# A change to a kernel

A Trainium2 kernel in raw Bass. Each change is traced through the code before it is run; then its result is given, and at the end why.

## The inputs

From the reference program:

~~~python
kernel_name = 'mk_gnn_preln_d4_gnn_r32_ba7d56'
~~~

The reference program's inputs, by name, type and shape:

~~~text
x: float32 [3125, 64]
src: int32 [53125]
dst: int32 [53125]
edge_attr_3: float32 [53125, 3]
edge_attr_64: float32 [53125, 64]
edge_weight: float32 [53125]
L0_gnn_W_self: float32 [64, 64]
L0_gnn_b_self: float32 [64]
L0_gnn_W_neigh: float32 [64, 64]
L0_gnn_b_neigh: float32 [64]
L1_gnn_Wd1: float32 [3, 64]
L1_gnn_bd1: float32 [64]
L1_gnn_g1: float32 [64]
L1_gnn_b1: float32 [64]
L1_gnn_Wd2: float32 [64, 64]
L1_gnn_bd2: float32 [64]
L1_gnn_g2: float32 [64]
L1_gnn_b2: float32 [64]
L1_gnn_W1: float32 [64, 64]
L1_gnn_W2: float32 [64, 64]
L1_gnn_W3: float32 [64, 64]
L2_gnn_u: float32 [16, 64]
L2_gnn_W1: float32 [128, 64]
L2_gnn_b1: float32 [64]
L2_gnn_g1: float32 [64]
L2_gnn_be1: float32 [64]
L2_gnn_W2: float32 [128, 64]
L2_gnn_b2: float32 [64]
L2_gnn_g2: float32 [64]
L2_gnn_be2: float32 [64]
~~~

## The kernel

This version passes the check below. Parts that the changes do not touch are left out, as marked.

~~~python
import numpy as np
import concourse.bass as bass
from concourse import mybir
from contextlib import ExitStack
F32 = mybir.dt.float32
BF16 = mybir.dt.bfloat16
F32R = mybir.dt.float32r
I32 = mybir.dt.int32
U8 = mybir.dt.uint8
U16 = mybir.dt.uint16
U32 = mybir.dt.uint32
ALU = mybir.AluOpType
ACT = mybir.ActivationFunctionType
AX = mybir.AxisListType.X
N, D, E = 3125, 64, 53125
CH = 512
J = CH // 128
HALF = -(-E // (2 * CH)) * CH
NCH = HALF // CH
NIT = NCH // 2
B0 = E - HALF
OVER = HALF - B0
LASTA = CH - OVER
NB = -(-N // 128)
NBP = NB + 1
NPAIR = NBP // 2
NLAST = N - (NB - 1) * 128
PARTS = {"a": slice(0, 16), "b": slice(16, NB)}
PAIRS = {"a": range(0, 8), "b": range(8, NPAIR)}
NQ = NIT // 2
NROW = 2 * NCH
# ... lines 32 to 38 stand in the diff
NW = NBP * D
NV = NB * D
NSCRATCH = 13504
HR, HC = 125, E // 125
HSTEP = 2 * 8
HPRE = HC - NIT * HSTEP
BIG = 1e30
EPS = 1e-5
def build(nc, T, out):
    ctx = ExitStack()
    with ctx:
        def sb(name, shape, dt=F32):
            return ctx.enter_context(nc.sbuf_tensor(name, shape, dt))
        sems = {}
        def S(name, slot=None):
            key = name if slot is None else f"{name} [{slot}]"
            if key not in sems:
                sems[key] = ctx.enter_context(nc.semaphore(key.replace(" ", "_").strip("]").replace("[", "")))
            return sems[key]
        ring_unit = {
# ... lines 59 to 62 left out
            "L2 scan stored": 16, "d stored": 16, "in transposed": 1,  "logits made": 1, "m carried": 1,
            "m evacuated": 1, "m scanned": 1, "m transposed": 1, "neg made": 1,
            "out transposed": 1,
            "s scanned": 1, "scan stored": 16, "scanned": 1,
# ... lines 67 to 70 left out
        def n_chunks(before, n, each=1):
            return past(n + before * NIT, each)
# ... lines 73 to 82 left out
        def after(layer, m):
            some = MULTIPLIED[layer] + [NCH]
            return range(some[m] + 1, some[m + 1])
# ... lines 86 to 89 left out
        def n_scanned(layer, n):
            return n_chunks(layer, n)
# ... lines 92 to 97 left out
        stages = {
# ... lines 99 to 109 left out
            "DVE": ("x cleared", "consts cleared", "h0 made", "src converted", "indices made", "keep rows made", "weights ready", "first onehots made",
# ... lines 111 to 113 left out
                "L2 merged a", "L2 merged b", "node bn mean part made", "node bn var part made",
                "node bn ready", "h3 made a", "h3 made b", "h3 split", "x4 made a", "x4 made b"),
        }
        def stage(name):
            engine = next(e for e in stages if name in stages[e])
            return S(f"{engine} stages"), stages[engine].index(name) + 1
# ... lines 120 to 128 left out
        segs = [dram("scan0", (2 * HALF, D)), dram("scan1", (2 * HALF, 3 * D)),
                dram("scan2", (2 * HALF, D)), dram("scan3", (2 * HALF, D))]
        d_dram = dram("d_mlp", (128, HALF))
        src_row = nc.dram_tensor("src_row", (2, HALF), U16, kind="Internal").ap()
        quarter_dram = nc.dram_tensor("src_quarter", (2, NCH, 3, CH), U8, kind="Internal").ap()
        keep_dram = nc.dram_tensor("keep_rows", (2, HALF), U8, kind="Internal").ap()
# ... lines 135 to 137 left out
        keep_r = rounded_over("rounded_keep", [128, HALF // 4])
        keep = sb("keep", [128, HALF], U8)
        rounded = rounded_over("rounded", [128, 2 * NU * 2 * CH + 2 * NW])
        arena = sb("arena", [128, HALF])
# ... lines 142 to 152 left out
        upper = sb("upper", [128, 128])
        both = sb("both", [128, 128])
        small = sb("small", [128, 8, 32])
# ... lines 156 to 168 left out
        stats = brow_full[:, :, :].rearrange("p r d -> p (r d)")[:, 0:NCH * 6]
# ... lines 170 to 174 left out
        ea3 = sb("ea3", [128, NCH, X3])
# ... lines 176 to 186 left out
        def take(start, whole=arena):
# ... lines 188 to 221 left out
        parts = {2: [kept(NW).rearrange("p (b d) -> p b d", d=D) for _ in range(2)],
                 3: [exact(NW).rearrange("p (b d) -> p b d", d=D) for _ in range(2)]}
# ... lines 224 to 229 left out
        agg = a(NB * 3 * D)
        assert rounded.shape[1] <= NSCRATCH + NB * 3 * D
        h = a(NW).rearrange("p (b d) -> p b d", d=D)
        tmp = a(NW).rearrange("p (b d) -> p b d", d=D)
# ... lines 234 to 255 left out
        def halves_of(arr, w=1):
            return bass.AP(tensor=arr.tensor, offset=0, ap=[[B0 * w, 2], [1, HALF * w]])
# ... lines 258 to 267 left out
        def scans_stored(engine, layer):
            for k in range(4 if layer == 2 else 2):
                if layer == 2:
                    engine.wait_ge(S("L2 scan stored", k), past(NIT // 2, 16))
                else:
                    engine.wait_ge(S("scan stored", k), n_scan_stored(layer, NIT))
# ... lines 274 to 276 left out
        def _(sp):
            def load_by_row(dst, src, done, w=1):
                for hf in range(2):
                    sp.dma_start(dst[hf * NCH:(hf + 1) * NCH, :],
                                 bass.AP(tensor=src.tensor, offset=hf * B0 * w, ap=[[CH * w, NCH], [1, CH * w]])) \
                        .then_inc(S(done), 16)
            for name, unit in ring_unit.items():
                for k in range(4 if name == "L2 scan stored" else 2):
# ... lines 285 to 294 left out
            for hf in range(2):
                sp.dma_start(dst_rows[hf * NCH:hf * NCH + 1, 1:CH + 1], T["dst"][hf * B0:hf * B0 + CH].unsqueeze(0)) \
                    .then_inc(S("dst rows loaded"), 16)
                sp.dma_start(dst_rows[hf * NCH + 1:(hf + 1) * NCH, :],
                             bass.AP(tensor=T["dst"].tensor, offset=hf * B0 + CH - 1,
                                     ap=[[CH, NCH - 1], [1, CH + 1]])).then_inc(S("dst rows loaded"), 16)
            sp.dma_start(dst_pm[0:HR, :], T["dst"].rearrange("(p t) -> p t", p=HR)).then_inc(S("dst by row loaded"), 16)
            sp.wait_ge(*stage("consts cleared"))
            def load_blocks(done, matrices):
                for sl in halves:
                    for slot, m in matrices:
                        sp.dma_start(W[sl, slot, sl], m).then_inc(S(done), 16)
# ... lines 307 to 321 left out
            for n, b in enumerate((T["L0_gnn_b_self"], T["L0_gnn_b_neigh"])):
# ... lines 323 to 327 left out
            def load_keep():
                for first, end, done in ((0, NFIRST * CH, "first keep loaded"), (NFIRST * CH, HALF, "keep loaded")):
                    for hf in range(2):
                        sp.dma_start(keep[halves[hf], first:end], keep_dram[hf, first:end].partition_broadcast(64)) \
                            .then_inc(S(done), 16)
# ... lines 333 to 341 left out
            with sp.Fori(0, NIT) as i:
# ... lines 343 to 367 left out
            def l1_body(i, first=False, more=True):
                for k in range(2):
                    if more:
# ... lines 371 to 377 left out
            with sp.Fori(1, NIT - 1) as i:
                l1_body(i)
            l1_body(NIT - 1, more=False)
            l1_store(NIT - 1, 1)
# ... lines 382 to 385 left out
            def load_rows(layer, m):
                if m >= 2:
                    sp.wait_ge(S(f"L{layer} DVE onehots made"), (m - 1) * len(DVE_U[layer]))
                    if ACT_U[layer]:
                        sp.wait_ge(S(f"L{layer} distances made"), (m - 1) * len(ACT_U[layer]))
                c = MULTIPLIED[layer][m]
                for hf in range(2):
                    sp.dma_start(rowb[m % 2][:, hf * CH:(hf + 1) * CH],
                                 src_row[hf, c * CH:(c + 1) * CH].partition_broadcast(128)) \
                        .then_inc(S(f"L{layer} rows loaded", m % 2), 16)
            def load_quarters(layer, m):
                if m >= 2:
                    sp.wait_ge(S(f"L{layer} quarters picked", 1), m - 1)
                for hf in range(2):
                    sp.dma_start(quarter[m % 2][halves[hf], :, :],
                                 quarter_dram[hf, MULTIPLIED[layer][m]].partition_broadcast(64)) \
                        .then_inc(S(f"L{layer} quarters loaded", m % 2), 16)
# ... lines 403 to 408 left out
                                 .rearrange("(p j) d -> p j d", j=J)).then_inc(S("ea loaded", c % 2), 16)
            for m in range(2):
                load_rows(2, m)
                load_quarters(2, m)
            for c in range(2):
                load_ea(c)
            for c in range(NCH):
                m = MULTIPLIED[2].index(c) if c in MULTIPLIED[2] else None
                if m is not None and m + 2 < len(MULTIPLIED[2]):
                    load_rows(2, m + 2)
                if c + 2 < NCH:
                    load_ea(c + 2)
                if c - 1 in MULTIPLIED[2] and MULTIPLIED[2].index(c - 1) + 2 < len(MULTIPLIED[2]):
# ... lines 422 to 427 stand in the diff
                    sp.wait_ge(S("evacuated", k), n_evacuated(2, i + 1))
                    sp.dma_start(scan_rows(2, i, k), ostage2[slot].rearrange("p h j d -> p h (j d)")) \
# ... lines 430 to 438 stand in the diff
                m = MULTIPLIED[3].index(c) if c in MULTIPLIED[3] else None
                if m is not None and m + 3 < len(MULTIPLIED[3]):
                    load_rows(3, m + 3)
                store_scan(3, c // 2, c % 2)
                if m is not None and m + 2 < len(MULTIPLIED[3]):
                    load_quarters(3, m + 2)
            sp.wait_ge(*stage("L2 merged b"))
            tail_row(3, D)
            r = PARTS["a"]
            sp.wait_ge(*stage("x4 made a"))
            sp.dma_start(out[0:r.stop * 128, :].rearrange("(b p) d -> p b d", p=128), x[:, r, :]) \
                .then_inc(S("out stored"), 16)
            sp.wait_ge(*stage("x4 made b"))
# ... lines 452 to 456 left out
        def _(pool):
            pool.memset(ident[:, :], 0.0).then_inc(S("consts begun"), 1)
            pool.memset(upper[:, :], 1.0).then_inc(S("consts begun"), 1)
# ... lines 460 to 464 left out
            pool.affine_select(out=upper[:, :], in_=upper[:, :], compare_op=ALU.is_ge, fill=0.0, base=0,
                               pattern=[[1, 128]], channel_multiplier=-1).then_inc(S("ident made"), 1)
            for n, name in enumerate(("L1_gnn_bd1", "L1_gnn_g1", "L1_gnn_b1", "L1_gnn_bd2", "L1_gnn_g2", "L1_gnn_b2",
# ... lines 468 to 473 left out
            def gather_chunk(layer, k, i, out, done):
                for j in range(J):
                    for hf in range(2):
                        pool.indirect_dma_start(
                            out=out[:, j, hf, :], out_offset=None, in_=tab[layer],
                            in_offset=bass.IndirectOffsetOnAxis(
                                ap=idx[:, j, hf * NCH + 2 * i + k:hf * NCH + 2 * i + k + 1].bitcast(U32), axis=0)) \
                            .then_inc(done, 16)
# ... lines 482 to 489 left out
            def wide_gathers():
                for i in range(NIT):
# ... lines 492 to 494 left out
            def last_rows(layer, width):
# ... lines 496 to 503 left out
                for part, r in PARTS.items():
                    for b in range(r.start, r.stop):
                        pool.indirect_dma_start(
                            out=agg[:, b * width:(b + 1) * width], out_offset=None, in_=segs[layer],
# ... lines 508 to 519 left out
            for g, c in enumerate(FETCHED[2]):
# ... lines 521 to 526 left out
            for g, c in enumerate(FETCHED[3]):
# ... lines 528 to 532 left out
        def _(pe):
            def to_channels(src, made, done, part=None, b=0):
# ... lines 535 to 538 left out
                last.then_inc(stage_of(done), 1)
            def linear(rhs, b, done, part=None):
# ... lines 541 to 543 left out
                last.then_inc(stage_of(done), 1)
            def rows_transposed(rows, n, bank, done):
# ... lines 546 to 548 left out
                last.then_inc(stage_of(done), 1)
# ... lines 550 to 562 left out
            pe.wait_ge(*stage("first onehots made"))
# ... lines 564 to 595 left out
            def l0_in(i, k):
                pe.wait_ge(S("L0 msg made", k), past(i + 1))
                pe.wait_ge(S("scanned", 1 - k), n_scanned(0, i + k))
# ... lines 599 to 601 left out
            def l0_out(i, k):
                pe.wait_ge(S("scanned", k), n_scanned(0, i + 1))
# ... lines 604 to 607 left out
            def l0_hist(i):
                pe.wait_ge(S("onehots made"), i + 1)
# ... lines 610 to 614 left out
            def l0_body(i, first=False, more=True):
                g = events(i, first)
                if more:
# ... lines 618 to 624 left out
                if more:
# ... lines 626 to 638 left out
                if more:
# ... lines 640 to 646 left out
            for i in range(1, NIT - 1):
                l0_body(i)
            l0_body(NIT - 1, more=False)
            l0_out(NIT - 1, 1)
            pe.wait_ge(*stage("counts copied"))
            nc.tensor.matmul(P[:, 7, 64:64 + NB], upper[:, :], small[:, 0, 0:NB], start=True, stop=True)
            nc.tensor.matmul(P[:, 7, 96:96 + NB], ones[:, :], small[:, 0, 0:NB], start=True, stop=True) \
                .then_inc(stage_of("prefix made"), 1)
            mlp2_products()
            pe.wait_ge(S("norms2 made"), past(NIT))
            for k in range(2):
                pe.wait_ge(S("gelu made"), past(events(NIT) + k))
                norm_transpose(1, k)
            pe.wait_ge(*stage("span parts made"))
            nc.tensor.matmul(P[:, 7, 128:130], ones[:, :], small[:, 7, 0:2], start=True, stop=True) \
                .then_inc(stage_of("span parts summed"), 1)
            pe.wait_ge(*stage("rows indexed"))
            pe.wait_ge(S("gelu made"), past(events(NIT) + 2))
# ... lines 665 to 681 left out
            def l1_out_m(i, k):
                pe.wait_ge(S("m scanned", k), past(i + 1))
# ... lines 684 to 687 left out
            def l1_out(i, k):
                pe.wait_ge(S("scanned", k), n_scanned(1, i + 1))
                pe.wait_ge(S("evacuated", 1 - k), n_evacuated(1, i + k))
                for n, run in enumerate((srun[k], orun[k])):
# ... lines 692 to 712 left out
            with pe.Fori(1, NIT) as i:
                l1_body(i)
            l1_out(NIT - 1, 1)
            pe.wait_ge(S("evacuated", 1), n_evacuated(1, NIT))
# ... lines 717 to 721 left out
            def multiply(layer, m, hf, bank):
                if m:
                    pe.wait_ge(S(f"L{layer} first quarter copied", hf), m)
                    pe.wait_ge(S(f"L{layer} quarters picked", hf), m)
                for u in range(NU):
                    if u in ACT_U[layer]:
                        pe.wait_ge(S(f"L{layer} ACT onehots made"), m * len(ACT_U[layer]) + ACT_U[layer].index(u) + 1)
                    else:
                        pe.wait_ge(S(f"L{layer} DVE onehots made"), m * len(DVE_U[layer]) + DVE_U[layer].index(u) + 1)
                    for t in range(2):
                        b = 4 * u + 2 * t
                        for n in range(len(parts[layer]) if b < NB else 0):
                            last = nc.tensor.matmul(P[:, bank + t, :],
                                                    parts[layer][n][:, b:b + 2, :].rearrange("p b d -> p (b d)"),
                                                    tile(layer, m, u)[:, hf * CH:(hf + 1) * CH],
                                                    start=(u == 0 and n == 0), stop=(b + 4 >= NB and n == len(parts[layer]) - 1))
                    if hf == 1:
                        last.then_inc(S(f"L{layer} onehots used"), 1)
                if hf == 0:
                    last.then_inc(S(f"L{layer} first half multiplied"), 1)
# ... lines 742 to 749 left out
            def l2_chunk(c):
                k = c % 2
                if c + 1 < NCH:
# ... lines 753 to 766 left out
            for m, c in enumerate(MULTIPLIED[2]):
                multiply(2, m, 0, 4)
# ... lines 769 to 771 left out
                multiply(2, m, 1, 6)
                for other in after(2, m):
                    l2_chunk(other)
            def combine(tag):
                for n, name in enumerate(("mean", "var")):
# ... lines 777 to 780 left out
            with pe.Fori(0, NIT) as i:
                for k in range(2):
                    pe.wait_ge(S("scanned", k), n_scanned(2, i + 1))
# ... lines 784 to 787 left out
            pe.wait_ge(S("evacuated", 0), n_evacuated(2, NIT))
            pe.wait_ge(S("evacuated", 1), n_evacuated(2, NIT))
# ... lines 790 to 793 left out
            for part, banks in (("a", (0, 1)), ("b", (2, 3))):
                to_channels(tmp, f"L2 merged {part}", f"agg2 transposed {part}", part)
                pe.wait_ge(*stage(f"agg2T copied {part}"))
                for q in banks:
                    w = min(512, NPAIR * 128 - q * 512)
                    last = nc.tensor.matmul(P[:, 4 + q, 0:w], W[:, W2B, :], agg[:, q * 512:q * 512 + w],
# ... lines 800 to 803 left out
            for part in PARTS:
                pe.wait_ge(*stage(f"z activated {part}"))
                for q in PAIRS[part]:
                    last = nc.tensor.transpose(PF[:, q * 128:(q + 1) * 128], agg[:, q * 128:(q + 1) * 128],
                                               ident[:, :])
                last.then_inc(stage_of(f"z transposed {part}"), 1)
            def l3_out(i, k):
                pe.wait_ge(S("scanned", k), n_scanned(3, i + 1))
                pe.wait_ge(S("evacuated", k), n_evacuated(3, i))
                for j in range(J):
                    last = nc.tensor.transpose(P[:, 6 + k, j * 128:(j + 1) * 128], scanb[k][:, j::J], ident[:, :])
                last.then_inc(S("out transposed", k), 1)
            def l3_in(c):
                g = FETCHED[3].index(c)
                pe.wait_ge(S("gathered", g % 4), n_gathered(3, g // 4 + 1))
                if g >= 2:
                    before = FETCHED[3][g - 2]
                    pe.wait_ge(S("scanned", before % 2), n_scanned(3, before // 2 + 1))
                for j in range(J):
# ... lines 823 to 839 stand in the diff
                act.wait_ge(*stage(need))
                nc.scalar.activation(dst, src, ACT.Copy, scale=scale).then_inc(stage_of(done), 1)
            def evacuate(layer, i, k, bank):
                act.wait_ge(S("out transposed", k), n_out_transposed(layer, i + 1))
                act.wait_ge(S("scan stored", k), n_scan_stored(layer, i))
                nc.scalar.activation(ostage[k][:, :, :, :].rearrange("p h j d -> p j h d"),
                                     P[:, bank, :].rearrange("p (j h d) -> p j h d", h=2, d=D), ACT.Copy) \
                    .then_inc(S("evacuated", k), 1)
            copy(wgt[:, :, :].rearrange("p j r -> p (j r)"), P[:, 1, 0:J * NROW],
                 "edge weights transposed", "edge weights copied")
            act.wait_ge(*stage("edge attrs transposed"))
            for n in range(NX // 4):
                last = nc.scalar.activation(
# ... lines 853 to 880 left out
            def l0_body(i, n, slot, first=False, more=True):
                g = events(i, first)
                if more:
                    x3_copy(i + 1)
                gelu1(0, g + 1)
                if more:
                    squares(0, i + 1)
                gelu1(1, g + 2)
                if not first:
                    evacuate(0, i - 1, 1, 6)
                    second_gelus(n, slot, g + 3)
                if more:
                    squares(1, i)
                evacuate(0, i, 0, 6)
# ... lines 895 to 901 left out
            l0_body(NIT - 1, NQ - 1, 0, more=False)
            evacuate(0, NIT - 1, 1, 6)
            squares(1, NIT - 1)
            second_gelus(NQ - 1, 1, events(NIT) + 1)
            def copy_channels(dst, need, done, part):
                c = slice(PAIRS[part].start * 128, PAIRS[part].stop * 128)
                copy(dst[:, c], PF[:, c], f"{need} {part}", f"{done} {part}")
            def copy_nodes(dst, bank, need, done, part, scale=1.0):
                r = PARTS[part]
                copy(dst[:, r, :], PF[:, bank * 512:bank * 512 + NV].rearrange("p (b d) -> p b d", d=D)[:, r, :],
                     f"{need} {part}", f"{done} {part}", scale=scale)
# ... lines 913 to 936 left out
            def l1_negate(i, k):
                act.wait_ge(S("m scanned", k), past(i))
                nc.scalar.activation(neg[k], keep[:, at(i, k)], ACT.Copy, scale=BIG, bias=-BIG) \
                    .then_inc(S("neg made", k), 1)
            def l1_body(i, first=False, more=True):
                for k in range(2):
# ... lines 943 to 947 left out
                    before = (i, 0) if k == 1 else (i - 1, 1)
                    if k == 1 or not first:
                        l1_evacuate_m(*before)
                    if k == 0:
                        l1_negate(i, 1)
                    elif more:
# ... lines 954 to 956 left out
                    if k == 1 or not first:
                        l1_evacuate(*before)
            l1_negate(0, 0)
            l1_body(0, first=True)
            with act.Fori(1, NIT - 1) as i:
                l1_body(i)
            l1_body(NIT - 1, more=False)
            l1_evacuate_m(NIT - 1, 1)
            l1_evacuate(NIT - 1, 1)
# ... lines 966 to 970 left out
            def distances_and_onehots(layer, m):
                made = m * len(ACT_U[layer])
                temps = distance[layer]
                act.wait_ge(S(f"L{layer} rows loaded", m % 2), 32 * (m // 2 + 1))
                def distances(n):
                    if made + n >= len(temps):
                        act.wait_ge(S(f"L{layer} ACT onehots made"), made + n - len(temps) + 1)
                    nc.scalar.activation(temps[(made + n) % len(temps)], rowb[m % 2], ACT.Abs,
                                         bias=rowcol[:, 1, ACT_U[layer][n]:ACT_U[layer][n] + 1]).then_inc(S(f"L{layer} distances made"), 1)
                for n in range(len(temps) - 1):
                    distances(n)
                for n, u in enumerate(ACT_U[layer]):
                    if n + len(temps) - 1 < len(ACT_U[layer]):
                        distances(n + len(temps) - 1)
                    act.wait_ge(S(f"L{layer} distances made"), made + n + 1)
                    if n_used(layer, m, u):
                        act.wait_ge(S(f"L{layer} onehots used"), n_used(layer, m, u))
                    nc.scalar.activation(tile(layer, m, u), temps[(made + n) % len(temps)], ACT.Relu, scale=-1.0, bias=1.0) \
                        .then_inc(S(f"L{layer} ACT onehots made"), 1)
            def first_quarter(layer, m, hf, bank):
                if hf == 0:
                    act.wait_ge(S(f"L{layer} first half multiplied"), m + 1)
                else:
                    act.wait_ge(S(f"L{layer} onehots used"), (m + 1) * NU)
                nc.scalar.activation(rows[m % 2][halves[hf], :], P[0:64, bank, :], ACT.Copy) \
                    .then_inc(S(f"L{layer} first quarter copied", hf), 1)
# ... lines 997 to 1001 left out
            def l2_chunk(c):
                i, k = c // 2, c % 2
                if c + 1 < NCH:
# ... lines 1005 to 1009 left out
                nc.scalar.activation(arena[:, at(i, k)], P[:, 2 + k, :], ACT.Identity, bias=cols[:, LB1:LB1 + 1]) \
                    .then_inc(S("hidden made", k), 1)
            distances_and_onehots(2, 0)
            copy_eaT(0)
            for m, c in enumerate(MULTIPLIED[2]):
                if m >= 2:
                    act.wait_ge(S("rows added"), m - 1)
                first_quarter(2, m, 0, 4)
# ... lines 1018 to 1020 left out
                if m + 1 < len(MULTIPLIED[2]):
                    distances_and_onehots(2, m + 1)
                first_quarter(2, m, 1, 6)
                for other in after(2, m):
                    l2_chunk(other)
            def activate(m):
                pair_m = arena[:, bass.ds(m * (2 * CH), 2 * CH)]
                nc.scalar.activation(pair_m, pair_m, ACT.Silu, bias=bn[:, 6:7], scale=bn[:, 5:6]) \
                    .then_inc(S("edges activated"), 1)
            def l2_evacuate(n, slot):
                i, k = n * 2 + slot // 2, slot % 2
                act.wait_ge(S("out transposed", k), n_out_transposed(2, i + 1))
                act.wait_ge(S("L2 scan stored", slot), past(n, 16))
                nc.scalar.activation(ostage2[slot].rearrange("p h j d -> p j h d"),
                                     P[:, k, :].rearrange("p (j h d) -> p j h d", h=2, d=D), ACT.Copy) \
                    .then_inc(S("evacuated", k), 1)
            def l2_body(n, more=True):
                for slot in range(4):
                    if more and slot % 2 == 0:
                        activate(n * 2 + 2 + slot // 2)
                    l2_evacuate(n, slot)
            act.wait_ge(*stage("edge bn ready"))
            activate(0)
            activate(1)
# ... lines 1045 to 1052 stand in the diff
            act.wait_ge(*stage("node bn ready"))
            for part in PARTS:
                c = slice(PAIRS[part].start * 128, PAIRS[part].stop * 128)
                nc.scalar.activation(agg[:, c], tabs[:, 0:NPAIR, :].rearrange("p b d -> p (b d)")[:, c],
# ... lines 1057 to 1075 stand in the diff
            steps = [0]
            def step(ins):
                steps[0] += 1
                ins.then_inc(S("dve step"), 1)
                dve.wait_ge(S("dve step"), steps[0])
            def bc(colmat, r=slice(0, NB)):
                return colmat[:, r].unsqueeze(2).to_broadcast([128, r.stop - r.start, D])
            def rsqrt(n, step, tuned=False):
                arg, res, t = (rs[:, m, n] for m in range(3))
                magic, first = (0x5f1ffff9, (0.703952253, 2.38924456)) if tuned else (0x5f3759df, (0.5, 3.0))
                step(v.tensor_scalar(t.bitcast(I32), arg.bitcast(I32), 1, None, ALU.arith_shift_right))
                step(v.tensor_scalar(res.bitcast(I32), t.bitcast(I32), -1.0, float(magic), ALU.mult, ALU.add))
                for c, m in (first, *[(0.5, 3.0)] * (1 if tuned else 2)):
                    step(v.scalar_tensor_tensor(t, res, -c, arg, ALU.mult, ALU.mult))
                    step(v.tensor_tensor(t, t, res, ALU.mult))
                    step(v.scalar_tensor_tensor(res, t, c * m, res, ALU.add, ALU.mult))
            def layernorm_relu(dst, done, r=slice(0, NB)):
                xs, xc, hs = x[:, r, :], tmp[:, r, :], dst[:, r, :]
                s1, s2 = small[:, 1, r], small[:, 2, r]
                step(v.reduce_sum(s1, xs, axis=AX))
                step(v.tensor_scalar(s1, s1, 1.0 / D, None, ALU.mult))
                step(v.tensor_tensor(xc, xs, bc(small[:, 1, :], r), ALU.subtract))
# ... lines 1098 to 1102 left out
                dve.sem_inc(stage_of(done), 1)
# ... lines 1104 to 1127 left out
            for m, s in ((Wd1[:, :, :], small[0:X3 + 1, 3, 0:2 * J]),
                         (brow[:, :, :], small[0:BROWS, 5, 0:2 * J]),
                         (W[:, WD2, :].rearrange("p (a d) -> p a d", d=D), small[:, 4, 0:2])):
# ... lines 1131 to 1151 left out
            def onehots(first, n):
# ... lines 1153 to 1157 left out
            onehots(slice(0, HPRE), HPRE).then_inc(stage_of("first onehots made"), 1)
# ... lines 1159 to 1199 left out
            def l0_scan(i, k):
                dve.wait_ge(S("in transposed", k), n_in_transposed(0, i + 1))
                dve.wait_ge(S("scanned", 1 - k), n_scanned(0, i + k))
                dve.wait_ge(S("out transposed", k), n_out_transposed(0, i))
                v.tensor_tensor_scan(scanb[k][:, :], keep[:, at(i, k)], P[:, 5, :],
                                     scanb[1 - k][:, CH - 1:CH], ALU.mult, ALU.add).then_inc(S("scanned", k), 1)
            def count(i):
                dve.wait_ge(S("hist added"), past(i))
                onehots(bass.ds(i * HSTEP + HPRE, HSTEP), HSTEP).then_inc(S("onehots made"), 1)
            def l0_body(n, m, first=False, more=True):
                i = n * 2 + m
                if not more:
# ... lines 1212 to 1216 left out
                if more:
# ... lines 1218 to 1233 left out
            l0_body(NQ - 1, 1, more=False)
            cnt, pre, tot, incl, end, ge = (small[:, n, 0:NB] for n in range(6))
            dve.wait_ge(S("hist added"), past(NIT))
# ... lines 1237 to 1252 left out
            norms(1, NIT - 1)
            for n, key in ((0, end), (1, pre)):
# ... lines 1255 to 1257 left out
                step(v.reduce_sum(small[:, 7, n:n + 1], incl, axis=AX))
# ... lines 1259 to 1267 left out
            for hf, (ne, nn) in zip(halves, ((B0, (NPAIR - 1) * 128 + NLAST), (HALF, (NPAIR - 1) * 128))):
# ... lines 1269 to 1280 left out
            aggs = agg[:, 0:NV].rearrange("p (b d) -> p b d", d=D)
            def merge_sum(layer, factor, done=None, then=None):
                spanf = small[:, 6, 0:NB]
# ... lines 1284 to 1288 left out
                for part, r in PARTS.items():
# ... lines 1290 to 1292 left out
                    if done:
                        dve.sem_inc(stage_of(f"{done} {part}"), 1)
# ... lines 1295 to 1304 left out
            with dve.Fori(0, NIT) as i:
                for k in range(2):
# ... lines 1307 to 1310 left out
                    dve.wait_ge(S("m scanned", 1 - k), past(i + k))
# ... lines 1312 to 1317 left out
                    v.tensor_tensor_scan(mrun[k][:, 1:CH + 1], neg[k], soft[k][:, CH:2 * CH], mrun[k][:, 0:1],
                                         ALU.add, ALU.max).then_inc(S("m scanned", k), 1)
                    dve.wait_ge(S("m scanned", k), past(i + 1))
# ... lines 1321 to 1330 left out
                    dve.wait_ge(S("scanned", 1 - k), n_scanned(1, i + k))
                    v.tensor_tensor_scan(srun[k], damp, num, srun[1 - k][:, CH - 1:CH],
                                         ALU.mult, ALU.add).then_inc(S("s scanned", k), 1)
                    dve.wait_ge(S("eu made", k), past(i + 1))
                    dve.wait_ge(S("s scanned", k), past(i + 1))
                    v.tensor_tensor_scan(orun[k], damp, val[k], orun[1 - k][:, CH - 1:CH],
                                         ALU.mult, ALU.add).then_inc(S("scanned", k), 1)
# ... lines 1338 to 1355 left out
            step(v.reciprocal(so[:, 0, :], so[:, 0, :]))
            step(v.tensor_tensor(span_max, so[:, 1, :], so[:, 0, :], ALU.mult))
            step(v.tensor_tensor(tmp[:, 0:NB, :], span_max.unsqueeze(1).to_broadcast([128, NB, D]), bc(span[:, :]),
                                 ALU.mult))
            step(v.tensor_tensor(x[:, 0:NB, :], x[:, 0:NB, :], tmp[:, 0:NB, :], ALU.add))
            g = agg.rearrange("p (b d) -> p b d", d=3 * D)
            sB, oB = g[:, :, D:2 * D], g[:, :, 2 * D:3 * D]
            for part, r in PARTS.items():
                dve.wait_ge(S(f"last rows {part}"), n_last_rows(1, part))
                step(v.reciprocal(sB[:, r, :], sB[:, r, :]))
                step(v.tensor_tensor(oB[:, r, :], oB[:, r, :], sB[:, r, :], ALU.mult))
                step(v.tensor_tensor(oB[:, r, :], oB[:, r, :], bc(solo[:, :], r), ALU.mult))
                step(v.tensor_tensor(x[:, r, :], x[:, r, :], oB[:, r, :], ALU.add))
                layernorm_relu(h, f"h2 made {part}", r)
            def split_table(layer, table, done):
                blocks = slice(0, table.shape[1])
                upper = agg[:, 0:NW].rearrange("p (b d) -> p b d", d=D)
                if table.shape[1] < NBP:
                    step(v.memset(upper[:, NB:NBP, :], 0.0))
                    step(v.memset(tmp[:, NB:NBP, :], 0.0))
                step(v.tensor_scalar(upper[:, blocks, :].bitcast(I32), table.bitcast(I32), -4096, None, ALU.bitwise_and))
                step(v.tensor_tensor(tmp[:, blocks, :], table, upper[:, blocks, :], ALU.subtract))
                step(v.tensor_copy(parts[layer][0], upper))
                step(v.tensor_copy(parts[layer][1], tmp))
                dve.sem_inc(stage_of(done), 1)
            def make_onehots(layer, m, blocks):
                dve.wait_ge(S(f"L{layer} rows loaded", m % 2), 32 * (m // 2 + 1))
                for u in blocks:
# ... lines 1384 to 1390 stand in the diff
                dve.wait_ge(S(f"L{layer} first quarter copied", hf), m + 1)
                for q in range(1, 4):
                    picked = v.copy_predicated(rows[m % 2][halves[hf], :], quarter[m % 2][halves[hf], q - 1, :],
                                               P[halves[q % 2], bank + q // 2, :])
                    if q < 3:
                        step(picked)
                picked.then_inc(S(f"L{layer} quarters picked", hf), 1)
            def edge_stats(c):
                i, k = c // 2, c % 2
                dve.wait_ge(S("hidden made", k), past(i + 1))
                if c in MULTIPLIED[2]:
                    m = MULTIPLIED[2].index(c)
                    dve.wait_ge(S("L2 quarters picked", 1), m + 1)
                    v.scalar_tensor_tensor(arena[:, at(i, k)], arena[:, at(i, k)], 0.0, rows[m % 2], ALU.add, ALU.add) \
                        .then_inc(S("rows added"), 1)
                    dve.wait_ge(S("rows added"), m + 1)
                v.bn_stats(stats[:, c * 6:(c + 1) * 6], arena[:, at(i, k)]).then_inc(S("stats made"), 1)
            dve.wait_ge(*stage("w1a copied b"))
            split_table(2, tabs[:, 0:NB, 0:D], "w1a split")
            make_onehots(2, 0, DVE_U[2])
            for m, c in enumerate(MULTIPLIED[2]):
                more = m + 1 < len(MULTIPLIED[2])
                pick(2, m, 0, 4)
                if m == 0:
                    edge_stats(0)
                if more:
                    make_onehots(2, m + 1, DVE_U[2][:3])
                pick(2, m, 1, 6)
                edge_stats(c)
                if more:
                    make_onehots(2, m + 1, DVE_U[2][3:])
                for other in after(2, m):
                    edge_stats(other)
            dve.wait_ge(S("stats made"), NCH)
            step(v.bn_stats(stats[0:64, (NCH - 1) * 6:NCH * 6], arena[0:64, (NCH - 1) * CH:(NCH - 1) * CH + LASTA]))
# ... lines 1426 to 1440 left out
                step(v.tensor_tensor(bn[:, 5:6], rs[:, 1, 0:1], cols[:, gcol:gcol + 1], ALU.mult))
                step(v.tensor_tensor(bn[:, 7:8], bn[:, 5:6], bn[:, 4:5], ALU.mult))
                step(v.tensor_tensor(bn[:, 6:7], cols[:, bcol:bcol + 1], bn[:, 7:8], ALU.subtract))
                dve.sem_inc(stage_of(f"{tag} ready"), 1)
            batchnorm("edge bn", 0, LG1, LBE1)
            step(v.memset(scanb[1][:, CH - 1:CH], 0.0))
            dve.wait_ge(S("first keep loaded"), 64)
            dve.wait_ge(S("keep loaded"), 64)
            with dve.Fori(0, NIT) as i:
                for k in range(2):
                    if k == 0:
                        dve.wait_ge(S("edges activated"), i + 1)
                    dve.wait_ge(S("scanned", 1 - k), n_scanned(2, i + k))
# ... lines 1454 to 1459 stand in the diff
            for n in range(3):
                step(v.bn_stats(stats[:, n * 6:(n + 1) * 6], z[:, n * 512:(n + 1) * 512]))
            step(v.bn_stats(stats[0:64, 18:24], z[0:64, 1536:1536 + NLAST]))
            step(v.bn_aggr(bn[0:64, 0:2], stats[0:64, 0:24]))
            step(v.bn_aggr(bn[64:128, 0:2], stats[64:128, 0:18]))
            batchnorm("node bn", 1, LG2, LBE2)
            step(v.memset(h[:, NB:NBP, :], 0.0))
            for part, r in PARTS.items():
                dve.wait_ge(*stage(f"z transposed {part}"))
                add_to_x(0, r)
                layernorm_relu(h, f"h3 made {part}", r)
            split_table(3, h, "h3 split")
            step(v.memset(scanb[1][:, CH - 1:CH], 0.0))
            def l3_scan(c):
                i, k = c // 2, c % 2
                if c in MULTIPLIED[3]:
                    m = MULTIPLIED[3].index(c)
                    dve.wait_ge(S("L3 quarters picked", 1), m + 1)
                    made = rows[m % 2]
                else:
                    g = FETCHED[3].index(c)
                    dve.wait_ge(S("in transposed", g % 2), n_in_transposed(3, g // 2 + 1))
                    made = P[:, 4 + g % 2, :]
                dve.wait_ge(S("scanned", 1 - k), n_scanned(3, i + k))
# ... lines 1484 to 1502 stand in the diff
            merge_sum(3, degpos[:, :], then=finish)
        for names in stages.values():
            got = [n for n in counted if n in names]
            assert got == list(names), [(a, b) for a, b in zip(got + [None] * 9, names) if a != b][:3]
def kernel(**inputs):
    import concourse.bacc as bacc
    from concourse.bass_utils import run_bass_kernel_spmd as run
    nc = bacc.Bacc("TRN2", target_bir_lowering=False, num_devices=1)
    arrays, args = {}, {}
    for name, value in inputs.items():
        value = np.ascontiguousarray(value)
        arrays[f"in_{name}"] = value
        args[name] = nc.dram_tensor(f"in_{name}", value.shape, mybir.dt.from_np(value.dtype),
# ... lines 1516 to 1519 left out
~~~

## The check

Each version is built for the chip and then run in the instruction-level simulator with its race detector on. The run must end, and the outputs must be finite and agree with the reference within bounds. A version can fail by a data race, a semaphore race, a deadlock, NaN or inf, wrong values, a read of memory that it has not written, or a refusal by the build. The simulator fills memory that was never written with NaN and refuses most reads of bytes that still belong to an earlier tile.

## Change 1, to the kernel above

~~~diff
--- before.py
+++ after.py
@@ -32,7 +32,7 @@
 NX = 3 * J
 NFIRST = 4
 NU = -(-NB // 4)
-MULTIPLIED = {2: [c for c in range(NCH) if c % 13 in (1, 3, 6, 8, 11)], 3: [c for c in range(NCH) if c % 5 in (1, 3)]}
+MULTIPLIED = {2: [c for c in range(NCH) if c % 13 in (1, 3, 6, 8, 11)], 3: [c for c in range(NCH) if c % 12 in (0, 2, 5, 7, 9)]}
 FETCHED = {layer: [c for c in range(NCH) if c not in some] for layer, some in MULTIPLIED.items()}
 ACT_U = {2: (2, 5), 3: (1, 4)}
 DVE_U = {layer: tuple(u for u in range(NU) if u not in some) for layer, some in ACT_U.items()}
@@ -422,6 +422,10 @@
                     load_quarters(2, MULTIPLIED[2].index(c - 1) + 2)
             sp.wait_ge(S("L2 onehots used"), len(MULTIPLIED[2]) * NU)
             load_keep()
+            sp.wait_ge(S("L2 quarters picked", 1), len(MULTIPLIED[2]))
+            for m in range(2):
+                load_rows(3, m)
+                load_quarters(3, m)
             with sp.Fori(0, NIT // 2) as n:
                 for slot in range(4):
                     i, k = n * 2 + slot // 2, slot % 2
@@ -430,9 +434,6 @@
                         .then_inc(S("L2 scan stored", slot), 16)
             sp.wait_ge(*stage("L1 tail merged"))
             tail_row(2, D)
-            for m in range(2):
-                load_rows(3, m)
-                load_quarters(3, m)
             node_table(3, "h3 made", h)
             load_rows(3, 2)
             for c in range(NCH):
@@ -823,17 +824,17 @@
                     last = nc.tensor.transpose(P[:, 4 + g % 2, j::J], pair(g % 2, g // 2 % 2, j), ident[:, :])
                 last.then_inc(S("in transposed", g % 2), 1)
             pe.wait_ge(*stage("h3 split"))
+            multiply(3, 0, 0, 0)
+            multiply(3, 0, 1, 2)
             for m, c in enumerate(MULTIPLIED[3]):
-                multiply(3, m, 0, 0)
-                if m == 0:
-                    l3_in(0)
-                for before in range(MULTIPLIED[3][m - 1] if m else 0, c):
-                    l3_out(before // 2, before % 2)
-                multiply(3, m, 1, 2)
+                if m + 1 < len(MULTIPLIED[3]):
+                    multiply(3, m + 1, 0, 0)
                 for other in after(3, m):
                     l3_in(other)
-            for c in range(MULTIPLIED[3][-1], NCH):
-                l3_out(c // 2, c % 2)
+                if m + 1 < len(MULTIPLIED[3]):
+                    multiply(3, m + 1, 1, 2)
+                for done in (c, *after(3, m)):
+                    l3_out(done // 2, done % 2)
         @block.scalar
         def _(act):
             def copy(dst, src, need, done, scale=1.0):
@@ -1045,8 +1046,10 @@
             with act.Fori(0, NIT // 2 - 1) as n:
                 l2_body(n)
             l2_body(NIT // 2 - 1, more=False)
+            distances_and_onehots(3, 0)
             for part in PARTS:
                 copy_channels(agg, "agg2 transposed", "agg2T copied", part)
+            act.wait_ge(S("L3 ACT onehots made"), len(ACT_U[3]))
             act.wait_ge(*stage("z made b"))
             nc.scalar.activation(tabs[:, 0:NPAIR, :].rearrange("p b d -> p (b d)"), PF[:, 2048:2048 + NPAIR * 128],
                                  ACT.Identity, bias=cols[:, LB2:LB2 + 1]).then_inc(stage_of("z copied"), 1)
@@ -1057,19 +1060,20 @@
                                      ACT.Silu, bias=bn[:, 6:7], scale=bn[:, 5:6]) \
                     .then_inc(stage_of(f"z activated {part}"), 1)
             act.wait_ge(*stage("z activated b"))
-            distances_and_onehots(3, 0)
-            for m, c in enumerate(MULTIPLIED[3]):
-                if m >= 2:
-                    before = MULTIPLIED[3][m - 2]
-                    act.wait_ge(S("scanned", before % 2), n_scanned(3, before // 2 + 1))
-                first_quarter(3, m, 0, 0)
-                for before in range(MULTIPLIED[3][m - 1] if m else 0, c):
-                    evacuate(3, before // 2, before % 2, 6 + before % 2)
-                if m + 1 < len(MULTIPLIED[3]):
-                    distances_and_onehots(3, m + 1)
-                first_quarter(3, m, 1, 2)
-            for c in range(MULTIPLIED[3][-1], NCH):
-                evacuate(3, c // 2, c % 2, 6 + c % 2)
+            act.wait_ge(*stage("z transposed b"))
+            distances_and_onehots(3, 1)
+            for m, c in enumerate([None] + MULTIPLIED[3]):
+                if m < len(MULTIPLIED[3]):
+                    if m >= 2:
+                        before = MULTIPLIED[3][m - 2]
+                        act.wait_ge(S("scanned", before % 2), n_scanned(3, before // 2 + 1))
+                    first_quarter(3, m, 0, 0)
+                    if 0 < m < len(MULTIPLIED[3]) - 1:
+                        distances_and_onehots(3, m + 1)
+                    first_quarter(3, m, 1, 2)
+                if m:
+                    for done in (c, *after(3, m - 1)):
+                        evacuate(3, done // 2, done % 2, 6 + done % 2)
         @block.vector
         def _(dve):
             v = nc.vector
@@ -1384,7 +1388,7 @@
                     if n_used(layer, m, u):
                         dve.wait_ge(S(f"L{layer} onehots used"), n_used(layer, m, u))
                     v.tensor_scalar(tile(layer, m, u), rowb[m % 2], rowcol[:, 0, u:u + 1], None, ALU.is_equal, ALU.add,
-                                    accum_out=small[:, 6, u:u + 1]) \
+                                    accum_out=small[:, 6, NB + u:NB + u + 1]) \
                         .then_inc(S(f"L{layer} DVE onehots made"), 1)
             def pick(layer, m, hf, bank):
                 dve.wait_ge(S(f"L{layer} quarters loaded", m % 2), 32 * (m // 2 + 1))
@@ -1454,6 +1458,9 @@
                     dve.wait_ge(S("out transposed", k), n_out_transposed(2, i))
                     v.tensor_tensor_scan(scanb[k][:, :], keep[:, at(i, k)], arena[:, at(i, k)],
                                          scanb[1 - k][:, CH - 1:CH], ALU.mult, ALU.add).then_inc(S("scanned", k), 1)
+            for k in range(2):
+                dve.wait_ge(S("scanned", k), n_scanned(2, NIT))
+            make_onehots(3, 0, DVE_U[3])
             merge_sum(2, invdeg[:, :], "L2 merged")
             dve.wait_ge(*stage("z copied"))
             z = tabs[:, 0:NPAIR, :].rearrange("p b d -> p (b d)")
@@ -1484,19 +1491,24 @@
                 dve.wait_ge(S("out transposed", k), n_out_transposed(3, i))
                 v.tensor_tensor_scan(scanb[k][:, :], keep[:, at(i, k)], made,
                                      scanb[1 - k][:, CH - 1:CH], ALU.mult, ALU.add).then_inc(S("scanned", k), 1)
-            make_onehots(3, 0, DVE_U[3])
-            l3_scan(0)
+            make_onehots(3, 1, DVE_U[3])
+            pick(3, 0, 0, 0)
+            pick(3, 0, 1, 2)
+            l3_scan(MULTIPLIED[3][0])
             for m, c in enumerate(MULTIPLIED[3]):
-                more = m + 1 < len(MULTIPLIED[3])
-                pick(3, m, 0, 0)
+                following = m + 1 < len(MULTIPLIED[3])
+                more = m + 2 < len(MULTIPLIED[3])
+                if following:
+                    pick(3, m + 1, 0, 0)
                 if more:
-                    make_onehots(3, m + 1, DVE_U[3][:-1])
-                pick(3, m, 1, 2)
-                l3_scan(c)
-                if more:
-                    make_onehots(3, m + 1, DVE_U[3][-1:])
+                    make_onehots(3, m + 2, DVE_U[3][:2])
                 for other in after(3, m):
                     l3_scan(other)
+                if more:
+                    make_onehots(3, m + 2, DVE_U[3][2:])
+                if following:
+                    pick(3, m + 1, 1, 2)
+                    l3_scan(MULTIPLIED[3][m + 1])
             def finish(part, r):
                 step(v.tensor_tensor(x[:, r, :], x[:, r, :], tmp[:, r, :], ALU.add))
                 dve.sem_inc(stage_of(f"x4 made {part}"), 1)
~~~

### Trace

1. The hunks in order.
 - `MULTIPLIED[3]` goes from c%5 in (1,3) to c%12 in (0,2,5,7,9); `FETCHED[3]` is its complement.
 - SP: row and quarter loads for layer 3, m = 0, 1, move ahead of the layer-2 scan-store loop, behind a new wait on `L2 quarters picked`[1].
 - PE: the layer-3 loop runs one product ahead; banks 0..3 for products, 4/5 for `l3_in`, 6/7 for `l3_out`.
 - ACT: `distances_and_onehots(3, 0)` moves before `copy_channels`, with a wait; (3, 1) follows `z transposed b`; the loop is pipelined.
 - DVE: `accum_out` moves to `small[:, 6, NB + u]`; `make_onehots(3, 0)` moves before `merge_sum(2)`; the loop is reordered.

2. Sizes. E=53125, CH=512: HALF = 52·1024/2... ceil(53125/1024)=52, HALF=26624, NCH=52, NIT=26. NB=25, NBP=26, NPAIR=13, NU=7. `MULTIPLIED[3]`: 0,2,5,7,9,12,14,17,19,21,24,26,29,31,33,36,38,41,43,45,48,50: 22 entries. FETCHED has 30: 1,3,4,6,8,10,11,13,15,16,18,20,22,23,... `after(3, m)`: 0→{1}, 1→{3,4}, 2→{6}, 3→{8}, 4→{10,11}, last (50)→{51}. Chunk 0 is multiplied, so no chunk lies before the first entry, and (c, *after) covers 0..51 once. MULTIPLIED[2] has 20 entries (5 per 13, four periods).

3. `accum_out`: `small` is [128, 8, 32]; columns NB+u = 25..31 for u in 0..6. In range with nothing to spare. Why moved: `merge_sum` writes `spanf = small[:, 6, 0:NB]`, and no DVE wait that covers the early one-hots' writes of the old columns would lie between them and that write of layer 2's merge. Row 6 columns 25..31 lie outside 0:NB. The layer-2 calls also now write there; does another user hold `small[:, 6, 25:32]`? Printed uses of small are rows 0, 1, 2, 3, 4, 5, 7 and 0:NB of row 6. Closed on printed lines.

4. Does `small` rows 1, 2 of layernorm, `ge = small[:,5,0:NB]`, matter? Unchanged.

5. SP row loads. `load_rows(3, 0)` writes `rowb[0]`, last read by layer-2 one-hots m=18 and distances. The preceding wait on `L2 onehots used` at 20·7=140 means PE consumed every one-hot, so every DVE tile and ACT Relu was made, after its distance was read. Quarters: `L2 quarters picked`[1] at 20 covers the last pick, hf 1; the hf 0 pick is earlier on DVE, completion ordered through PE's `multiply` waits only for m... For m=19, DVE's hf 1 picks include `step` waits after the hf 0 pick; same queue, and `step` waits on own counter, not on the hf 0 final increment. The engine is in-order, and the original relied on the same semaphore inside `load_quarters`; hf 1 waits on `first quarter copied`[1], and the `step`s of q=1,2 complete afterwards on a FIFO engine. Closed. `keep` shares bytes with `keep_r`, not visibly rowb.

6. `load_rows(3, 2)`, still after `node_table(3, ...)`, waits `L3 DVE onehots made` ≥ 1·5 and `L3 distances made` ≥ 2, both from m=0: produced early now. rowb[0] again; ring increments 32·(m//2+1) consistent. Two loads in flight on the same slot? m=0's 32 was consumed by then. In the SP loop, c=0 gives m=0: `load_rows(3, 3)` waits DVE made ≥10, distances ≥4: made by `make_onehots(3,1)` and `distances(3,1)`. Then `store_scan(3,0,0)` waits on evacuated chunk 0. Then `load_quarters(3, 2)` waits picked[1] ≥1.

7. SP deadlock question. DVE in trip m=0: pick(1,0), `make_onehots(3, 2)` first two (rows 2 loaded, already issued), scan chunk 1, the remaining three one-hots, pick(1,1), scan chunk 2. Trip m=1: pick(2, 0) needs quarters 2, issued after `store_scan(3,0)`, which needs evacuate(0). `make_onehots(3, 3)` needs rows 3, issued at c=0 before the store. Trip m=2: make_onehots(3,4), rows 4 issued at c=2 after store 1; store 1 needs evacuate(1). ACT evacuates 0 and 1 at loop m=1 after first_quarter(1). Within that iteration ACT does first_quarter(1,0), `distances_and_onehots(3, 2)`, first_quarter(1,1), evacuate 0, 1. PE: multiply(0) both, multiply(1,0), l3_in(1), multiply(1,1), l3_out(0), l3_out(1).

8. One-hot tile reuse. `tile` and `n_used` are hidden; layer 3 has 2·... `rounded` holds 2·NU tiles, so tile(m) reuses m-2. make_onehots(3, 2) then needs product 0 fully used; PE finished it earlier. ACT's distances_and_onehots(3,2) likewise. In trip m, DVE makes one-hots m+2 needing m done: done. PE's multiply(m+2, 0) comes in its trip m+1. No cycle.

9. PE multiply(1,0) waits `first quarter copied`[0] ≥1 and picked[0] ≥1: ACT's m=0 iteration, DVE's pre-loop pick. multiply(m,1) waits the hf 1 counterparts. PE's multiply(0, 1) has m=0, no waits on banks 2, 3. Banks 0..3 at layer-3 start: PF spans from bank 0 and `z transposed` writes PF[:, 0:1664], banks 0..3; read by DVE's `add_to_x` before "h3 split". Closed; PE waits "h3 split". ACT's evacuate uses 6/7; z products lie in 4..7 (`PF[:, 2048:]`), read by "z copied" before.

10. ACT first_quarter(3,0,0) writes rows[0]; first_quarter for m ≥2 waits the scan of MULTIPLIED[m-2]. ACT iteration m=2 waits scanned chunk 0: DVE pre-loop. Iteration m=3 waits chunk 2: end of DVE trip 0, needing pick(1,1). pick(2,0) in trip 1 needs first_quarter(2,0), which waits chunk 0. No cycle. ACT iteration m=2: first_quarter(2,0) waits `first half multiplied` 3, PE trip 1's first act. PE trip 0 ended in l3_out(0), l3_out(1): l3_out(1) needs evacuated... chunk 1 is (0,1), n_evacuated(3,0), satisfied by earlier layers; scanned 1 by DVE trip 0. Fine.

11. PE trip 1: l3_in(3), l3_in(4): g=1, 2; g=2 waits the scan of FETCHED[0]=1, done in trip 0. l3_out(2), (3), (4): l3_out(2) waits evacuate(0), evacuated in ACT m=1; l3_out(4) waits evacuate(2), ACT iteration m=2 after first_quarter(2,1), which needs multiply(2,1), issued before l3_out(2). `l3_scan(4)` on DVE waits `out transposed` for chunk 2 (i=2 needs two of k=0: chunks 0 and 2).

12. Follow that. DVE trip m=1: scans after(3,1) = {3, 4} run before pick(2,1). l3_scan(4) waits l3_out(2). multiply(2,1) waits `first quarter copied`[1] ≥2 and `quarters picked`[1] ≥2, both from product 1 (ACT iteration m=1 and DVE trip 0), and one-hots 2, made in the same two. So l3_out(2) proceeds without DVE trip 1's pick. Last trip: m=21, after {51}; following false; l3_scan(51) waits out 49 from PE trip 20. Closed. Pair case generally: l3_scan of a+2 needs l3_out(a), after multiply(m+1,1), needing picked m and one-hots m+1, both ready.

13. ACT one-hots in trip 1: ACT m=2 makes distances 3 between quarters, rows 3 issued at SP c=0 before its store. For m=3, rows 4 issued at c=2, after store 1; fine. DVE trip 1 pick(2,0): quarters 2 after store 0: evacuated at ACT m=1, needing l3_out(0), PE trip 0 after multiply(1,1). ACT iteration m=1 ends there. Trip 2: pick(3,0) needs quarters 3, loaded at c=2 after store 2, needing evacuate(2) in ACT m=2; reached. DVE trip 2 scans 6, needs l3_out(4), needing evacuate(2). Fine. Trip 2 one-hots 4 need rows 4 at c=2, after store 1. Good.

14. Early one-hots' memory. `make_onehots(3, 0)` and ACT's distances run before `merge_sum(2)`. tile(3,0,u) lies in `rounded` or arena; layouts hidden. DVE waits both `scanned` at layer-2 end, so arena and keep reads are complete. ACT is different: `distances_and_onehots(3, 0)` follows `l2_body`, whose last evacuate waits `out transposed` of the last chunk, thus of scan completion, covering arena reads. `distance[3]` and ACT tiles are therefore behind every layer-2 scan as well. Does `merge_sum(2)` with `last_rows` write agg over tiles? `assert rounded.shape[1] <= NSCRATCH + NB*3*D` shows rounded fits in 13504 words plus agg's 4800: 2·7·2·512 = 14336, plus 2·26·64 = 3328, total 17664 words. So `rounded` overlays arena 0..17664, reaching into agg from 13504 by 4160 words. Layer-2 `last_rows` gathers into agg[:, 0:1600] (words 13504..15104), and agg2T goes to agg[:, 0:1664].

15. Which tiles lie at words above 13504? If tiles come first, 14 tiles of 1024 words fill 0..14336: tile index 13 (m=1, u=6) covers 13312..14336, overlapping agg; m=0's tiles occupy 0..7168. `parts[3]` comes from `exact`, elsewhere in hidden order. The author delays product 1's tiles until after `z transposed b` and after split_table, consistent with such a layout: only m=0 is early. But split_table uses agg as scratch and ACT's (3,1) tiles start after `z transposed b`, u=1 and 4 at tiles 8, 11: 8192..9216 and 11264..12288, below agg. DVE's (3,1), including tile 13, follows split_table on DVE itself. If parts come first, tile 13's end is 17664, and ACT's u=4 of m=1 would be 14592..15616, overlapping `upper`; the order is left out.

16. Distances in the early call: temps `distance[3]` placement hidden; its counters match: `L3 ACT onehots made` ≥2 before "z copied" tests self-completion. That wait suggests temps overlay tabs, which z copied overwrites. Then (3,1) distances would write into tabs while z is in use: z activation read tabs and `z activated b` is waited; bn_stats reads precede. Consistent. Does the early call write tabs while something reads it? Layer-2 table reads (w1a split) ended long before.

17. Forecast. No printed ordering fails; the riskiest access is ACT's early tile and temps writes before `merge_sum(2)`, closed against layer-2 scans by the last `out transposed` wait. The remaining exposure is the left-out scratch layout. A pass is expected.

Verdict before the run: it passes the check (chance of passing: 69 in 100).

### Result

The version failed with a data race.

~~~text
RaceCondition: Single-core race (core 0)
WRITE(arena) without proper synchronization with prior op WRITE(rounded) which is Activation instruction #908, but this WRITE is only synchronized with Activation instructions through #904.
Prior Instruction I-12880 : ACT Activation wait:S[L3_distances_made]>=4 out=[dt.float32r@rounded_set+14592:[[17664, 128], [1, 1024]]] in=[dt.float32@arena_set+21632:[[26624, 128], [1, 1024]], 1, -1, 0] func=ActivationFunctionType.Relu  update:S[L3_ACT_onehots_made]++1
Current Instruction I-15407 : DVE TensorScalarPtr out=[dt.int32@arena_set+13504:[[26624, 128], [1, 1664]]] in=[dt.int32@arena_set+18304:[[26624, 128], [1, 1664]], -4096] op0=AluOpType.bitwise_and reverse0=False op1=AluOpType.bypass reverse1=False apply_transpose=False is_tensor_scalar_addr=False is_scalar_tensor_tensor=False is_tensor_tensor_scan=False negate_second_output=False  update:S[dve_step]++1
~~~

## Trying a fix

Step 15 found this in its second layout. ACT's Relu #908 writes `rounded` 14592..15616 (m=1, u=4), `split_table(3)`'s `bitwise_and` on `upper` writes 13504..15168, and `z transposed b` precedes it. The `distances_and_onehots(3, 1)` call must instead wait for `h3 split`, after `upper`'s last read.

~~~diff
--- before.py
+++ after.py
@@ -1062,4 +1062,5 @@
             act.wait_ge(*stage("z activated b"))
             act.wait_ge(*stage("z transposed b"))
+            act.wait_ge(*stage("h3 split"))
             distances_and_onehots(3, 1)
             for m, c in enumerate([None] + MULTIPLIED[3]):
~~~

`h3 split` is raised after the stepped copies out of `upper`, so both the write and the read of 13504..15168 precede ACT's tile. No cycle is added: DVE reaches the split without any product 1 one-hot, and PE waits for the same stage. Product 0 tiles end likely at 10496, below `agg`. The remaining risk is a second fault in left-out scratch or gather lines, hidden by this race. Chance of passing: 82 in 100.

The patched version passed the check.

The race is gone and no second fault shows; the patched version was not run on a chip. The wait cures the fault but orders more than that one Relu needs: the distances and the u = 1 tile, likely at 11520..12544, clear of `upper`, now also wait, so their overlap with the layernorm and split is given up. A wait before the u = 4 Relu alone would likely do. The places of the u = 1 tile, of any further temporaries and of the product 0 tiles rest on left-out lines.

## Why change 1 failed

The Trainium skill's big-picture page says that engines order only through semaphores; `z transposed b` ends PE's reads and orders nothing that DVE does afterwards.

Before the change, m = 1 came after `first_quarter(3, 0, 0)`, which waits for `L3 first half multiplied`; PE issues that product after its wait on `h3 split`. A chip is exposed too: depending on timing, one-hots or the split table are overwritten.

The trace in hindsight. Step 15 stated the harmful layout and let the harmless one stand because the code was "consistent with such a layout". That inferred safety from the author's intent.

The printed code argued against tiles first, if `parts[3]` fill the 2·NW that the size of `rounded` adds. They would start at 14336, so `v.tensor_copy(parts[layer][0], upper)` would copy 13504..15168 onto 14336..16000, partly over its own source; the skill's VectorE page shows that partly overlapping copies can go wrong, yet the kernel before the change passed. That is a hint and no proof. With one part on each side, tile 11 spans 12928..13952 and still meets `agg`. The message gives 14592, which is 3328 + 11 · 1024 and so fits both parts before the tiles.

No step asked what orders the Relu against `split_table`; none of the failing version's printed waits does. Step 17's "No printed ordering fails" is therefore false, and the patched version passes once that order is supplied. Step 17 also named product 0's early writes as the riskiest access, where the race was in product 1's. Step 16's guess that the temporaries overlay `tabs` stays open: the message puts this one at arena word 21632, and the place of `tabs` is left out.

To carry over. When one engine's work on a tile that may share bytes with scratch is moved earlier, list every scratch view over the new slot's bytes, and find the semaphore that ends that scratch's use. If the layout is unprinted, try each candidate order against the copies that the passing code must already survive.
